# A change to a kernel

A Trainium2 kernel in raw Bass. Each change is traced through the code before it is run; then its result is given, and at the end why.

## The inputs

From the reference program:

~~~python
kernel_name = 'mk_sandwich_d2_jaxref_r8_6951f2'
~~~

The reference program's inputs, by name, type and shape:

~~~text
L0_attn_x: float32 [16, 512, 128]
L0_attn_A: float32 [128]
L0_attn_B: float32 [128, 128]
L0_attn_W: float32 [128, 128]
L0_attn_b: float32 [128]
L0_ffn_n1_w: float32 [128]
L0_ffn_n2_w: float32 [128]
L0_ffn_wq: float32 [128, 128]
L0_ffn_wk: float32 [128, 128]
L0_ffn_wv: float32 [128, 128]
L0_ffn_wo: float32 [128, 128]
L0_ffn_qn_w: float32 [8]
L0_ffn_kn_w: float32 [8]
L0_ffn_gate_w: float32 [4, 128]
L0_ffn_e0_up: float32 [256, 128]
L0_ffn_e0_down: float32 [128, 256]
L0_ffn_e1_w1: float32 [256, 128]
L0_ffn_e1_w2: float32 [256, 128]
L0_ffn_e1_down: float32 [128, 256]
L0_ffn_e2_l1: float32 [256, 128]
L0_ffn_e2_l2: float32 [256, 256]
L0_ffn_e2_l3: float32 [256, 256]
L0_ffn_e2_l4: float32 [128, 256]
L0_ffn_e3_down: float32 [128, 128]
L0_ffn_e3_up: float32 [256, 128]
L0_ffn_e3_out: float32 [128, 256]
L1_attn_Wa_w: float32 [32, 128]
L1_attn_Wa_b: float32 [32]
L1_attn_log_gamma: float32 []
L1_attn_WB_w: float32 [32, 128]
L1_attn_WB_b: float32 [32]
L1_attn_WC_w: float32 [128, 32]
L1_attn_WC_b: float32 [128]
L1_attn_D_skip: float32 [128]
L1_attn_ln_w: float32 [128]
L1_attn_ln_b: float32 [128]
L1_ffn_w_gate: int32 [384, 128]
L1_ffn_w_up: int32 [384, 128]
L1_ffn_w_down: int32 [128, 384]
~~~

## The kernel

This version passes the check below. Parts that the changes do not touch are left out, as marked.

~~~python
import math
from contextlib import ExitStack
import numpy as np
import concourse.bass as bass
from concourse import mybir
F32 = mybir.dt.float32
BF16 = mybir.dt.bfloat16
I32 = mybir.dt.int32
ALU = mybir.AluOpType
ACT = mybir.ActivationFunctionType
AX = mybir.AxisListType
P = 128
B, T, D = 16, 512, 128
NT = T // P
TILES = B * NT
LN_EPS = 1e-5
RMS_EPS = 1.1920929e-07
HEADS, HD = 16, 8
PAIRS = HEADS // 2
GROUP = 4
MASKED = 32
WIDE = D - MASKED
STATE = 32
# ... lines 24 to 35 left out
def constant_table():
# ... lines 37 to 45 left out
    turn = 2 * np.pi * ((n * f) % STATE) / STATE
    alt = (-1.0) ** np.arange(STATE)
    re, im = np.cos(turn), -np.sin(turn)
# ... lines 49 to 62 left out
    put("earlier", np.tile((e[None, :] < e[:, None]).astype(float).reshape(1, 16), (P, 1)))
    return c.astype(np.float32)
def pipeline(eng, depth, *stages, unroll=2):
    lead = -(-(depth + 1) // unroll) * unroll
    def peeled(step):
        for s, work in stages:
            if 0 <= step - s < B:
                work((step - s) // unroll, (step - s) % unroll)
    for step in range(lead):
        peeled(step)
    with eng.Fori(0, (B - lead) // unroll) as i:
        for n in range(unroll):
            for s, work in stages:
                p = (n - s) % unroll
# ... lines 77 to 95 stand in the diff
    return stat.unsqueeze(2).to_broadcast([P, NT, D])
def layer_stats(nc, dve, src, stats, moments):
    for t in range(NT):
        nc.vector.bn_stats(stats[:, t, :], src[:, t, :])
    dve.drain()
# ... lines 101 to 103 left out
def build(nc, io):
    with ExitStack() as whole:
        def sb(name, shape, dt=F32, ctx=whole):
            return ctx.enter_context(nc.sbuf_tensor(name, shape, dt))
        X = sb("X", [P, TILES, D])
        XL = sb("XL", [P, TILES, D])
# ... lines 110 to 112 left out
        bank = [whole.enter_context(nc.psum_tensor(f"bank{n}", [P, 512], F32)) for n in range(8)]
        stack = nc.dram_tensor("qk_parts", (B, 3, 2, P, T), BF16, kind="Internal").ap()
        values = nc.dram_tensor("v_ones", (B, P, NT * HEADS * (HD + 1)), F32, kind="Internal").ap()
        common = dict(scratch=(stack, values), nc=nc, io=io, X=X, XL=XL, const=const, ident=ident, minus_half=minus_half, bank=bank)
        for phase in PHASES:
            with ExitStack() as ctx:
                phase(ctx=ctx, sb=lambda name, shape, dt=F32, ctx=ctx: sb(name, shape, dt, ctx),
                      sem=lambda name, ctx=ctx: ctx.enter_context(nc.semaphore(name)), **common)
# ... lines 121 to 126 left out
def first_layer(nc, io, X, XL, const, ident, minus_half, bank, ctx, sb, sem, scratch):
    BT, WT = sb("s1_BT", [P, P]), sb("s1_WT", [P, P])
    Acol, Arow = sb("s1_A", [P, 1]), sb("s1_Abc", [P, T])
    bias, ones = sb("s1_bias", [1, NT * D]), sb("s1_ones", [1, P])
    stats, moments = sb("s1_stats", [P, NT, 6]), sb("s1_moments", [P, 2, 2, NT, 2])
    ve, rstd = sb("s1_ve", [P, 2, 2, NT]), sb("s1_rstd", [P, 2, 2, NT])
    xl, z = sb("s1_xl", [P, 2, NT, D]), sb("s1_z", [P, 2, NT, D])
# ... lines 134 to 138 left out
    xl_ready, turned, xT_ready, u_ready = sem("s1_xl_ready"), sem("s1_turned"), sem("s1_xT_ready"), sem("s1_u_ready")
# ... lines 140 to 144 left out
    with nc.Block() as block:
        @block.sync
        def _(sp):
            sp.dma_start(const[:, :], io["consts"][:, :]).then_inc(loaded, 16)
            for n in range(4):
                sp.dma_start(X[:, n * PIECE:(n + 1) * PIECE, :], x_dram[:, n * PIECE:(n + 1) * PIECE, :]).then_inc(x_in[n], 16)
                if n == 0:
# ... lines 152 to 154 left out
                    for t in range(NT):
                        sp.dma_start(bias[:, t * D:(t + 1) * D], io["b"].rearrange("(a f) -> a f", a=1)).then_inc(loaded, 16)
        @block.vector
        def _(dve):
# ... lines 159 to 162 left out
            def x_stats(i, p):
                b = 2 * i + p
                if isinstance(b, int):
# ... lines 166 to 169 left out
                layer_stats(nc, dve, tiles(X, b), stats, moments[:, p, 0, :, :])
                nc.vector.tensor_scalar(ve[:, p, 0, :], moments[:, p, 0, :, 1], LN_EPS, None, ALU.add).then_inc(var1, 1)
                dve.drain()
            def normalise(i, p):
                b = 2 * i + p
                dve.wait_ge(rstd1, b + 1)
                dve.wait_ge(turned, counted(b - 1))
                for t in range(NT):
                    last = nc.vector.tensor_scalar(xl[:, p, t, :], X[:, b * NT + t, :], moments[:, p, 0, t, 0:1],
# ... lines 179 to 181 left out
            def scan(i, p):
                b = 2 * i + p
                dve.wait_ge(u_ready, b + 1)
                dve.wait_ge(y_ready, counted(b - 1))
# ... lines 186 to 192 left out
            def normalise_y(i, p):
                b = 2 * i + p
                dve.wait_ge(rstd2, b + 1)
                dve.wait_ge(added, counted(b - 1))
# ... lines 197 to 203 left out
        def _(pool):
# ... lines 205 to 211 left out
            def add(i, p):
                b = 2 * i + p
                pool.wait_ge(z_ready, b + 1)
                nc.gpsimd.tensor_tensor(tiles(X, b), tiles(X, b), z[:, p, :, :], ALU.add).then_inc(added, 1)
            pipeline(pool, STAGES, (4, add), (0, invert_x), (3, invert_y))
        @block.scalar
        def _(act):
            def copy_xT(i, p):
                b = 2 * i + p
                act.wait_ge(turned, b + 1)
                act.wait_ge(u_ready, counted(b - 1))
# ... lines 223 to 225 left out
        def _(pe):
            pe.wait_ge(loaded, LOADS)
            pe.wait_ge(filled, 1)
            def turn(i, p):
                b = 2 * i + p
                pe.wait_ge(xl_ready, b + 1)
                pe.wait_ge(xT_ready, counted(b - 1))
                for t in range(NT):
                    last = nc.tensor.transpose(xT_bank[p][:, t * P:(t + 1) * P], xl[:, p, t, :], ident)
                last.then_inc(turned, 1)
            def project(i, p):
                b = 2 * i + p
                pe.wait_ge(xT_ready, b + 1)
                pe.wait_ge(h_ready, counted(b - 1))
                nc.tensor.matmul(u_bank[p][:, :], BT[:, :], xT[:, p, :], start=True, stop=True).then_inc(u_ready, 1)
            def output(i, p):
                b = 2 * i + p
                pe.wait_ge(h_ready, b + 1)
                pe.wait_ge(z_ready, counted(b - 1))
# ... lines 245 to 249 left out
            pipeline(pe, STAGES, (3, output), (2, project), (1, turn))
ROWS = SLOTS * HD * 2
SHIFTED = ROWS + 6
def qkv_layer(nc, io, X, XL, const, ident, minus_half, bank, ctx, sb, sem, scratch):
    STAGES = 7
    Wq, Wk, Wv = sb("q_Wq", [P, D]), sb("q_Wk", [P, D]), sb("q_Wv", [P, D])
# ... lines 256 to 258 left out
    h, hT = sb("q_h", [P, 2, NT, D]), sb("q_hT", [P, 2, T])
    sq, rroot, qn, rest = sb("q_sq", [P, 2, 2, T]), sb("q_rroot", [P, 2, 2, T]), sb("q_qn", [P, 2, 2, T]), sb("q_rest", [P, 2, 2, T])
# ... lines 261 to 263 left out
    var1, rstd1, h_ready, turned, hT_ready = sem("q_var"), sem("q_rstd"), sem("q_h_ready"), sem("q_turned"), sem("q_hT_ready")
# ... lines 265 to 270 left out
    stack, values = scratch
    with nc.Block() as block:
        @block.sync
        def _(sp):
            for dst, name in ((Wq, "WqT"), (Wk, "WkT"), (Wv, "WvT")):
                sp.dma_start(dst[:, :], io[name][:, :]).then_inc(loaded, 16)
            for n, name in enumerate(("n1_w", "qn_w", "kn_w")):
                sp.dma_start(cols[:, n:n + 1], column(io[name])).then_inc(loaded, 16)
            def store_v(i, p):
                b = 2 * i + p
                sp.wait_ge(v1_ready, b + 1)
                sp.dma_start(values[bass.ds(b, 1), :, :].rearrange("a p n -> (a p) n"),
                             v1[:, p, :, :, :].rearrange("p t h d -> p (t h d)")).then_inc(v_stored[p], 16)
            def store(i, p):
                b = 2 * i + p
                sp.wait_ge(low_ready, b + 1)
                sp.dma_start(stack[bass.ds(b, 1), :, :, :, :].rearrange("a c k r n -> (a r) c k n"),
                             parts[:, p, :, :, :]).then_inc(stored[p], 16)
            pipeline(sp, STAGES, (6, store), (4, store_v))
            for s in stored + v_stored:
                sp.wait_ge(s, B // 2 * 16)
        @block.vector
        def _(dve):
# ... lines 294 to 296 left out
            def x_stats(i, p):
                layer_stats(nc, dve, tiles(X, 2 * i + p), stats, moments[:, p, :, :])
# ... lines 299 to 302 left out
            def normalise(i, p):
                b = 2 * i + p
                dve.wait_ge(rstd1, b + 1)
                dve.wait_ge(turned, counted(b - 1))
                for t in range(NT):
                    nc.vector.tensor_scalar(XL[:, b * NT + t, :], X[:, b * NT + t, :], moments[:, p, t, 0:1], rstd[:, p, 0, t:t + 1],
                                            ALU.subtract, ALU.mult)
                    last = nc.vector.tensor_scalar(h[:, p, t, :], X[:, b * NT + t, :], moments[:, p, t, 0:1], rstd[:, p, 1, t:t + 1],
# ... lines 311 to 319 left out
            def leave(i, p):
                b = 2 * i + p
                dve.wait_ge(high_ready, b + 1)
                dve.wait_ge(low_ready, counted(b - 1))
                nc.vector.tensor_tensor(rest[:, p, :, :], qn[:, p, :, :], parts[:, p, 0, :, :], ALU.subtract).then_inc(rest_ready, 1)
            pipeline(dve, STAGES, (2, normalise), (4, norm), (0, x_stats), (5, leave))
        @block.gpsimd
        def _(pool):
# ... lines 328 to 331 left out
            def low(i, p):
                b = 2 * i + p
                pool.wait_ge(mid_ready, b + 1)
                nc.gpsimd.tensor_tensor(parts[:, p, 2, :, :], rest[:, p, :, :], parts[:, p, 1, :, :], ALU.subtract).then_inc(low_ready, 1)
            pipeline(pool, STAGES, (6, low), (0, invert))
        @block.scalar
        def _(act):
            act.wait_ge(loaded, 96)
            act.wait_ge(filled, 1)
            def copy_hT(i, p):
                b = 2 * i + p
                act.wait_ge(turned, b + 1)
                act.wait_ge(v_ready, counted(b - 1))
                nc.scalar.activation(hT[:, p, :], hT_bank[:, :], ACT.Copy, scale=cols[:, 0:1]).then_inc(hT_ready, 1)
            def squares(i, p):
                b = 2 * i + p
                act.wait_ge(qk_ready, b + 1)
                act.wait_ge(mean_ready, counted(b - 1))
# ... lines 350 to 355 left out
            def roots(i, p):
                b = 2 * i + p
                act.wait_ge(mean_ready, b + 1)
                act.wait_ge(qn_ready, counted(b - 1))
# ... lines 360 to 367 left out
            def mid(i, p):
                act.wait_ge(rest_ready, 2 * i + p + 1)
                nc.scalar.activation(parts[:, p, 1, :, :], rest[:, p, :, :], ACT.Copy).then_inc(mid_ready, 1)
            pipeline(act, STAGES, (6, mid), (4, roots), (3, squares), (5, high), (2, copy_hT))
        @block.tensor
        def _(pe):
            pe.wait_ge(loaded, 96)
            def turn(i, p):
# ... lines 376 to 380 left out
                last.then_inc(turned, 1)
            def project(i, p):
                b = 2 * i + p
                pe.wait_ge(hT_ready, b + 1)
                pe.wait_ge(qn_ready, counted(b - 1))
# ... lines 386 to 398 left out
            pipeline(pe, STAGES, (4, means), (3, project), (2, turn))
SCORE_UNITS = [(0, (h,)) for h in range(4)] + [(1, (h,)) for h in range(4)] + [(2, (0, 1)), (2, (2, 3)), (3, (0, 1, 2, 3))]
MAX_UNITS = [(0, (0, 1, 2, 3)), (1, (0, 1)), (1, (2, 3))] + [(2, (h,)) for h in range(4)] + [(3, (h,)) for h in range(4)]
UNITS = len(SCORE_UNITS)
GROUPS = HEADS // GROUP
SCORES = UNITS * GROUPS
# ... lines 405 to 430 stand in the diff
    V = sb("a_V", [P, 2, NT, HEADS, HD + 1])
    Wo = sb("a_Wo", [P, WIDE])
    identb, maskb = sb("a_identb", [P, P], BF16), sb("a_maskb", [P, P], BF16)
    E = [sb(f"a_E{kt}", [P, GROUP, T - P * kt]) for kt in range(NT)]
    neg = sb("a_neg", [P, NT, 2, PAIRS])
    nb, nr = sb("a_nb", [P, 2, NT, 2, 4], BF16), sb("a_nr", [P, NT, 2, 4])
    nparts = sb("a_nparts", [P, NT, 2, 3, 4])
    shiftT = sb("a_shiftT", [24, T], BF16)
    outT, inv = sb("a_outT", [P, T]), sb("a_inv", [P, NT * GROUP])
    ao, aoT = sb("a_ao", [P, NT, D]), sb("a_aoT", [P, T])
    loaded, prepared, ones_ready = sem("a_loaded"), sem("a_prepared"), sem("a_ones_ready")
    zeroed, pool_zeroed = sem("a_zeroed"), sem("a_pool_zeroed")
# ... lines 443 to 449 stand in the diff
    pool_tick = sem("a_pool_tick")
    score_bank, max_bank, pv_bank, turn_bank, misc_bank = bank[0:3], bank[3:5], bank[5], bank[6], bank[7]
    SCALE = float(HD) ** -0.5
    n_pv = GROUPS * NT
    def stack_count(b, p):
        return ((b + p) // 2 + 1) * 192 if isinstance(b, int) else (b - p) * 96 + 192 * (p + 1)
# ... lines 456 to 475 stand in the diff
        ops.memset(K[ROWS:SHIFTED, p, 1, :, :], 1.0)
        eng.drain()
        return ops.memset(K[ROWS:ROWS + 3, p, 1, :, :], 0.0)
    with nc.Block() as block:
        @block.sync
        def _(sp):
            sp.dma_start(Wo[:, :], io["WoT"][:, :]).then_inc(loaded, 16)
            def load(b, p, hf):
                pairs = slice(4 * hf, 4 * hf + 4)
                if not (isinstance(b, int) and b < 2):
                    sp.wait_ge(score_ready, (b - 2) * SCORES + (hf + 1) * SCORES // 2)
                for par in range(2):
                    src = stack[bass.ds(b, 1), :, :, par * 64:par * 64 + 64, :].rearrange("a c k (d r) n -> (a c) k d r n", r=PAIRS)
                    slot = 0
                    for c in range(3):
                        rows = slice((par * SLOTS + slot) * HD, (par * SLOTS + slot + 3 - c) * HD)
                        sp.dma_start(Q[rows, p, pairs, :],
                                     src[c:c + 1, 0, :, pairs, :].to_broadcast([3 - c, HD, 4, T])).then_inc(stacked[p][hf], 16)
                        sp.dma_start(K[rows, p, par, pairs, :],
                                     src[0:3 - c, 1, :, pairs, :]).then_inc(stacked[p][hf], 16)
                        slot += 3 - c
            def load_v(b, p):
                if not (isinstance(b, int) and b < 2):
                    sp.wait_ge(pv_done, (b - 1) * n_pv)
                sp.dma_start(V[:, p, :, :, :].rearrange("p t h d -> p (t h d)"),
                             values[bass.ds(b, 1), :, :].rearrange("a p n -> (a p) n")).then_inc(v_in[p], 16)
            def shift(m, p, hf):
                sp.wait_ge(shift_copied, 2 * m + hf + 1)
                sp.dma_start(Q[ROWS:SHIFTED, p, 4 * hf:4 * hf + 4, :], shiftT[:, :]).then_inc(shift_in[hf], 16)
            sp.wait_ge(zeroed, 1)
            load(0, 0, 0)
            load(0, 0, 1)
            load_v(0, 0)
            sp.wait_ge(pool_zeroed, 1)
            load(1, 1, 0)
            shift(0, 0, 0)
            load(1, 1, 1)
            load_v(1, 1)
            shift(0, 0, 1)
            with sp.Fori(0, B // 2 - 1) as i:
# ... lines 516 to 523 stand in the diff
        @block.tensor
        def _(pe):
            pe.wait_ge(loaded, 16)
            pe.wait_ge(prepared, 1)
            def step(kind, g, k, b, p):
                m, mp = b + 1, 1 - p
                im = (m - mp) // 2 if isinstance(m, int) else None
                if kind == "score":
# ... lines 532 to 540 stand in the diff
                        last = nc.tensor.matmul(score_bank[n % 3][:, x * wide:(x + 1) * wide], K[0:SHIFTED, p, h % 2, h // 2, kt * P:(kt + 1) * P],
                                                Q[0:SHIFTED, p, h // 2, kt * P:T], start=True, stop=True)
                    last.then_inc(score_ready, 1)
                if kind == "max":
# ... lines 545 to 552 stand in the diff
                        at = x * wide
                        nc.tensor.matmul(max_bank[n % 2][:, at:at + wide], Q[0:ROWS, mp, h // 2, qt * P:(qt + 1) * P],
                                         K[0:ROWS, mp, h % 2, h // 2, 0:wide], start=True, stop=False)
                        last = nc.tensor.matmul(max_bank[n % 2][:, at + wide - P:at + wide], identb[:, :], maskb[:, :],
                                                start=False, stop=True)
# ... lines 558 to 600 stand in the diff
                    if isinstance(b, int) and b < 0 and g == 1:
                        pe.wait_ge(ones_ready, 2)
            run(pe, step)
        @block.scalar
        def _(act):
            def step(kind, g, k, b, p):
                m, mp = b + 1, 1 - p
# ... lines 608 to 630 stand in the diff
        def _(dve):
            nc.vector.memset(K[:, 0, :, :, :].bitcast(F32), 0.0).then_inc(zeroed, 1)
            nc.vector.memset(pv_bank[:, :], 0.0)
            nc.vector.tensor_copy(identb[:, :], ident)
            nc.vector.tensor_copy(maskb[:, :], const_part(const, "mask")).then_inc(prepared, 1)
            shift_rows(nc.vector, dve, 0).then_inc(ones_ready, 1)
            dve.drain()
            def step(kind, g, k, b, p):
                m = b + 1
# ... lines 640 to 648 stand in the diff
                        dst = neg[:, qt, h0 % 2, h0 // 2:h0 // 2 + 1]
                    elif nh == 2:
                        dst = neg[:, qt, 0:2, h0 // 2]
# ... lines 652 to 660 stand in the diff
                    nc.vector.tensor_tensor(ao[:, :, 32 * g:32 * g + 32].rearrange("p t (j d) -> p t j d", d=HD),
                                            o[:, :, 0:HD].rearrange("p (t j) d -> p t j d", t=NT),
                                            inv[:, :].rearrange("p (t j) -> p t j", t=NT).unsqueeze(3).to_broadcast([P, NT, GROUP, HD]),
# ... lines 664 to 671 stand in the diff
        def _(pool):
            nc.gpsimd.memset(K[:, 1, :, :, :].bitcast(F32), 0.0).then_inc(pool_zeroed, 1)
            shift_rows(nc.gpsimd, pool, 1).then_inc(ones_ready, 1)
            pool.drain()
            def step(kind, g, k, b, p):
# ... lines 677 to 690 stand in the diff
                    pool.drain()
                    nc.gpsimd.tensor_copy(nparts[:, :, :, 0, :], nb[:, 0, :, :, :])
                    nc.gpsimd.tensor_tensor(nr[:, :, :, :], src, nb[:, 0, :, :, :], ALU.subtract)
                    pool.drain()
                    nc.gpsimd.tensor_copy(nb[:, 1, :, :, :], nr[:, :, :, :])
                    pool.drain()
                    nc.gpsimd.tensor_copy(nparts[:, :, :, 1, :], nb[:, 1, :, :, :])
                    nc.gpsimd.tensor_tensor(nparts[:, :, :, 2, :], nr[:, :, :, :], nb[:, 1, :, :, :], ALU.subtract).then_inc(nparts_ready, 1)
                    pool.drain()
            run(pool, step)
# ... lines 701 to 707 left out
MOE_TO = {"e0u": "H0", "e1a": "S1", "e1b": "H1", "e2a": "G1", "e3a": "G3", "e2b": "G2", "e3b": "H3", "e2c": "G4"}
MOE_LAST = {0: "H0", 1: "H1", 2: "G4", 3: "H3"}
def expert_layer(nc, io, X, XL, const, ident, minus_half, bank, ctx, sb, sem, scratch):
# ... lines 711 to 719 left out
    xf, z = sb("e_xf", [P, 2, NT, D]), sb("e_z", [P, 2, NT, D])
# ... lines 721 to 727 left out
    names = "var1 rstd1 var2 rstd2 xf_ready turned xfT_ready logits_ready logits_taken diff_ready exp_ready up_ready act_done mul_done out_ready out_taken z_ready added"
    (var1, rstd1, var2, rstd2, xf_ready, turned, xfT_ready, logits_ready, logits_taken, diff_ready, exp_ready, up_ready, act_done,
# ... lines 730 to 736 left out
    def up_free(eng, n, b):
# ... lines 738 to 740 left out
        if name == "e1b":
            eng.wait_ge(mul_done, b + 1)
        else:
            eng.wait_ge(act_done, b * n_act + act_at[name] + 1)
    def made(eng, name, b):
        if name == "H1":
            eng.wait_ge(mul_done, b + 1)
        elif name != "x":
            src = [k for k, v in MOE_TO.items() if v == name][0]
            eng.wait_ge(act_done, b * n_act + act_at[src] + 1)
    with nc.Block() as block:
# ... lines 752 to 761 left out
        def _(pe):
            pe.wait_ge(loaded, LOADS)
            def turn(i, p):
# ... lines 765 to 769 left out
                last.then_inc(turned, 1)
            def score(i, p):
# ... lines 772 to 778 left out
            def experts(i, p, steps):
                b = 2 * i + p
                for step in steps:
                    if step[0] == "up":
                        _, name, src, n_in, n_chunks = step
                        n = up_at[name]
                        up_free(pe, n, b)
                        made(pe, src, b)
                        for c in range(n_chunks):
                            for k in range(n_in):
                                rhs = xfT[:, p, :] if src == "x" else hid[src][:, k, :]
# ... lines 790 to 792 left out
                    else:
                        e = step[1]
# ... lines 795 to 804 left out
            pipeline(pe, STAGES, (3, lambda i, p: experts(i, p, MOE_ORDER[:half])), (2, score),
                     (3, lambda i, p: experts(i, p, MOE_ORDER[half:])), (1, turn))
        @block.scalar
        def _(act):
            act.wait_ge(loaded, LOADS)
            def copy_xfT(i, p):
                b = 2 * i + p
                act.wait_ge(turned, b + 1)
                nc.scalar.activation(xfT[:, p, :], xT_bank[:, :], ACT.Copy, scale=n2w[:, 0:1]).then_inc(xfT_ready, 1)
            def functions(i, p):
                b = 2 * i + p
                for n, (_, name, _, _, n_chunks) in enumerate(MOE_UPS):
                    if name == "e1b":
                        continue
                    act.wait_ge(up_ready, b * n_up + n + 1)
                    dst = hid[MOE_TO[name]]
# ... lines 821 to 824 left out
                    for c in range(n_chunks):
                        last = nc.scalar.activation(dst[:, c, :], up_banks[n % 2][c][:, :], ACT.Silu if name == "e1a" else ACT.Gelu)
# ... lines 827 to 829 left out
        def _(pool):
# ... lines 831 to 842 left out
            def add(i, p):
                b = 2 * i + p
                pool.wait_ge(z_ready, b + 1)
                nc.gpsimd.tensor_tensor(tiles(X, b), tiles(X, b), z[:, p, :, :], ALU.add).then_inc(added, 1)
            pipeline(pool, STAGES, (5, add), (0, invert_x), (2, exponentials), (4, invert_y))
        @block.vector
        def _(dve):
            earlier = const_part(const, "earlier").rearrange("p (i j) -> p i j", i=EXPERTS)
            def f_stats(i, p):
                layer_stats(nc, dve, tiles(XL, 2 * i + p), stats, moments)
# ... lines 853 to 856 left out
            def scale(i, p):
                b = 2 * i + p
                dve.wait_ge(rstd1, b + 1)
                dve.wait_ge(turned, counted(b - 1))
                for t in range(NT):
                    last = nc.vector.tensor_scalar(xf[:, p, t, :], XL[:, b * NT + t, :], rstd[:, p, 0, t:t + 1], None, ALU.mult)
                last.then_inc(xf_ready, 1)
                dve.drain()
            def differences(i, p):
# ... lines 866 to 873 left out
                nc.vector.tensor_reduce(out=top[:, :], in_=lg[:, :, :], axis=AX.X, op=ALU.max)
# ... lines 875 to 878 left out
            def weights(i, p):
                dve.wait_ge(exp_ready, 2 * i + p + 1)
                nc.vector.tensor_reduce(out=top[:, :], in_=pr[:, :, :], axis=AX.X, op=ALU.add)
# ... lines 882 to 895 left out
                nc.vector.tensor_reduce(out=tv[:, :, :], in_=cmp1[:, :, :, :], axis=AX.X, op=ALU.add)
# ... lines 897 to 899 left out
                nc.vector.tensor_reduce(out=top[:, :], in_=tv[:, :, :], axis=AX.X, op=ALU.add)
# ... lines 901 to 914 left out
            def combine(i, p, n_out):
                b, e = 2 * i + p, MOE_OUTS[n_out]
                dve.wait_ge(out_ready, b * EXPERTS + n_out + 1)
                for t in range(NT):
                    acc = XL[:, b * NT + t, MASKED:D]
# ... lines 920 to 923 left out
            def y_stats(i, p):
                layer_stats(nc, dve, tiles(XL, 2 * i + p), stats2, moments2[:, p, :, :])
                nc.vector.tensor_scalar(ve[:, p, 1, :], moments2[:, p, :, 1], LN_EPS, None, ALU.add).then_inc(var2, 1)
                dve.drain()
            def normalise_y(i, p):
                b = 2 * i + p
                dve.wait_ge(rstd2, b + 1)
                dve.wait_ge(added, counted(b - 1))
                for t in range(NT):
                    last = nc.vector.tensor_scalar(z[:, p, t, :], XL[:, b * NT + t, :], moments2[:, p, t, 0:1], rstd[:, p, 1, t:t + 1],
# ... lines 934 to 942 left out
def spectral_layer(nc, io, X, XL, const, ident, minus_half, bank, ctx, sb, sem, scratch):
# ... lines 944 to 950 left out
    A = sb("s3_A", [P, 2, SETS, T])
# ... lines 952 to 958 left out
    xn_ready, turned, xnT_ready, au_ready, au_taken = (sem(f"s3_{x}") for x in ("xn_ready", "turned", "xnT_ready", "au_ready", "au_taken"))
    xnT_bank, a_bank, u_bank = bank[0], bank[1], bank[2]
    LOADS = 16 * (9 + NT)
    with nc.Block() as block:
        @block.sync
        def _(sp):
# ... lines 965 to 971 left out
            for t in range(NT):
                sp.dma_start(out_b[:, t * D:(t + 1) * D], bcast_rows(io["WC_b"])).then_inc(loaded, 16)
        @block.vector
        def _(dve):
# ... lines 976 to 983 left out
            def normalise(i, p):
                b, q = 4 * i + p, p % 2
                dve.wait_ge(rstd1, b + 1)
                dve.wait_ge(turned, counted(b - 1))
# ... lines 988 to 1008 left out
        def _(act):
            act.wait_ge(loaded, LOADS)
            nc.scalar.activation(cols[:, 5:6], cols[:, 4:5], ACT.Sigmoid).then_inc(gamma_ready, 1)
            def copy_xnT(i, p):
                b = 4 * i + p
                act.wait_ge(turned, b + 1)
                act.wait_ge(au_ready, counted(b - 1))
# ... lines 1016 to 1023 left out
        def _(pe):
            pe.wait_ge(loaded, LOADS)
            def turn(i, p):
# ... lines 1027 to 1031 left out
                last.then_inc(turned, 1)
            def project(i, p):
# ... lines 1034 to 1044 left out
    with nc.Block() as block:
# ... lines 1046 to 1061 left out
        def _(act):
            for n in range(4):
                for s in range(SETS):
                    act.wait_ge(spec_ready, 2 * n + s + 1)
                    dst = A[:, n % 2, s, :] if n < 2 else hp_h[:, n % 2, 0, s * T:(s + 1) * T]
                    nc.scalar.activation(dst, bank[2 * n + s][:, :], ACT.Copy).then_inc(spec_taken, 1)
# ... lines 1068 to 1082 left out
        def _(dve):
# ... lines 1084 to 1101 left out
            by_re, by_im, step = by[:, 0, :, :], by[:, 1, :, :], by[:, 2, :, :]
# ... lines 1103 to 1155 left out
    with nc.Block() as block:
        @block.tensor
        def _(pe):
            def states(i, p):
                half = p // 4
                if p % 4 == 0:
                    lhs = slice(half * P, (half + 1) * P)
                    pe.wait_ge(h_taken, counted(2 * i + half - 1))
# ... lines 1164 to 1166 left out
            def output(i, p):
                b, j, half = 8 * i + p, p % 4, p // 4
                pe.wait_ge(h_taken, 2 * i + half + 1)
                pe.wait_ge(y_taken, counted(b - 1))
# ... lines 1171 to 1179 left out
        def _(act):
            def take(i, p):
                half = p // 4
                if p % 4 == 0:
                    act.wait_ge(h_ready, 2 * i + half + 1)
                    act.wait_ge(y_ready, counted(8 * i + 4 * half - 4))
# ... lines 1186 to 1188 left out
        def _(pool):
            def skips(i, p):
                b = 8 * i + p
                pool.wait_ge(y_taken, counted(b - 1))
# ... lines 1193 to 1197 left out
            def add(i, p):
                b = 8 * i + p
                pool.wait_ge(z_ready, b + 1)
                nc.gpsimd.tensor_tensor(tiles(X, b), tiles(X, b), z[:, p % 2, :, :], ALU.add).then_inc(added, 1)
            pipeline(pool, 4, (0, skips), (2, invert), (3, add), unroll=8)
        @block.vector
        def _(dve):
# ... lines 1205 to 1214 left out
            def normalise_y(i, p):
                b, q = 8 * i + p, p % 2
                dve.wait_ge(rstd2, b + 1)
                dve.wait_ge(added, counted(b - 1))
# ... lines 1219 to 1224 left out
def swiglu_layer(nc, io, X, XL, const, ident, minus_half, bank, ctx, sb, sem, scratch):
# ... lines 1226 to 1237 left out
    xl_ready, turned, xT_ready = sem("s4_xl_ready"), sem("s4_turned"), sem("s4_xT_ready")
# ... lines 1239 to 1243 left out
    with nc.Block() as block:
        @block.sync
        def _(sp):
# ... lines 1247 to 1250 left out
            with sp.Fori(0, B) as b:
                sp.wait_ge(added, b + 1)
                sp.dma_start(out_dram[:, bass.ds(b * NT, NT), :], tiles(X, b)).then_inc(stored, 16)
            sp.wait_ge(stored, 16 * B)
        @block.vector
        def _(dve):
# ... lines 1257 to 1267 left out
            def normalise(i, p):
                b = 2 * i + p
                dve.wait_ge(rstd1, b + 1)
                dve.wait_ge(turned, counted(b - 1))
# ... lines 1272 to 1276 left out
            def gate(i, p):
                b = 2 * i + p
                dve.wait_ge(yT_ready, counted(b - 1))
# ... lines 1280 to 1289 left out
            def normalise_y(i, p):
                b = 2 * i + p
                dve.wait_ge(rstd2, b + 1)
                dve.wait_ge(added, counted(b - 1))
# ... lines 1294 to 1300 left out
        def _(pool):
# ... lines 1302 to 1307 left out
            def add(i, p):
                b = 2 * i + p
                pool.wait_ge(z_ready, b + 1)
                nc.gpsimd.tensor_tensor(tiles(X, b), tiles(X, b), z[:, p, :, :], ALU.add).then_inc(added, 1)
            pipeline(pool, STAGES, (5, add), (0, invert_x), (4, invert_y))
        @block.scalar
        def _(act):
            def copy_xT(i, p):
                b = 2 * i + p
                act.wait_ge(turned, b + 1)
                act.wait_ge(up_ready, counted(HC * (b - 1)))
                nc.scalar.activation(xT[:, p, :], xT_bank[:, :], ACT.Copy).then_inc(xT_ready, 1)
            def silus(i, p):
                b = 2 * i + p
                for c in range(HC):
                    act.wait_ge(gate_ready, HC * b + c + 1)
                    act.wait_ge(hid_ready, counted(HC * b + c - 1))
                    nc.scalar.activation(silu[:, (p + c) % 2, :], gate_bank[(p + c) % 2][:, :], ACT.Silu).then_inc(silu_ready, 1)
            def copy_yT(i, p):
                b = 2 * i + p
                act.wait_ge(yT_ready, b + 1)
                act.wait_ge(y_ready, counted(b - 1))
# ... lines 1330 to 1332 left out
        def _(pe):
            pe.wait_ge(scaled, 1)
            def turn(i, p):
# ... lines 1336 to 1340 left out
                last.then_inc(turned, 1)
            def gate_and_up(i, p):
                b = 2 * i + p
                pe.wait_ge(xT_ready, b + 1)
                for c in range(HC):
                    pe.wait_ge(silu_ready, counted(HC * b + c - 1))
                    nc.tensor.matmul(gate_bank[(p + c) % 2][:, :], wg[:, c * P:(c + 1) * P], xT[:, p, :], start=True,
                                     stop=True).then_inc(gate_ready, 1)
                    pe.wait_ge(hid_ready, counted(HC * b + c - 1))
# ... lines 1350 to 1358 left out
            def turn_y(i, p):
                b = 2 * i + p
                pe.wait_ge(yT_copied, b + 1)
                pe.wait_ge(z_ready, counted(b - 1))
# ... lines 1363 to 1366 left out
def load_only(nc, io, X, XL, const, ident, minus_half, bank, ctx, sb, sem, scratch):
    l = sem("lo_in")
    with nc.Block() as block:
        @block.sync
        def _(sp):
            sp.dma_start(const[:, :], io["consts"][:, :]).then_inc(l, 16)
            sp.dma_start(X[:, :, :], io["x"].rearrange("b (t p) f -> p (b t) f", p=P)).then_inc(l, 16)
# ... lines 1374 to 1377 left out
def store_only(nc, io, X, XL, const, ident, minus_half, bank, ctx, sb, sem, scratch):
    out_done = sem("so_out")
    with nc.Block() as block:
        @block.sync
        def _(sp):
            sp.dma_start(io["out"].rearrange("b (t p) f -> p (b t) f", p=P), X[:, :, :]).then_inc(out_done, 16)
# ... lines 1384 to 1422 left out
~~~

## The check

Each version is built for the chip and then run in the instruction-level simulator with its race detector on. The run must end, and the outputs must be finite and agree with the reference within bounds. A version can fail by a data race, a semaphore race, a deadlock, NaN or inf, wrong values, a read of memory that it has not written, or a refusal by the build. The simulator fills memory that was never written with NaN and refuses most reads of bytes that still belong to an earlier tile. The race detector takes semaphore waits and drains, with what follows from them, as order. Queue order serves between TensorE's matmuls and transposes, except in the row-tile case below; on another engine it does not order a compute instruction's write after an earlier compute instruction's read, whatever the distance. It also counts as data races, when nothing orders them, two engines on one PSUM bank and 32-partition quadrant, reads included; two matmuls from different row tiles of one tiling mode into one bank and quadrant; and two Pool instructions in which different Q7 cores both read or both write the same 16 partitions, the cores being counted from each operand's start partition. A wait on an engine's compute instruction covers its earlier compute instructions. Most reads of SBUF or PSUM bytes last written under another tensor's name are refused, padding included.

## Change 1, to the kernel above

~~~diff
--- before.py
+++ after.py
@@ -77,19 +77,23 @@
                 work(i + (lead + n - s - p) // unroll, p)
     for step in range(B, B + depth - 1):
         peeled(step)
+class Linear:
+    def __init__(self, i, per, start, rest=0):
+        self.i, self.per, self.start, self.rest = i, per, start, rest
+    def __add__(self, n):
+        return Linear(self.i, self.per, self.start, self.rest + n)
+    def __sub__(self, n):
+        return self + -n
+    def __mul__(self, n):
+        return Linear(self.i, self.per * n, self.start * n, self.rest * n)
+    def __rmul__(self, n):
+        return self * n
+    __radd__ = __add__
 def counted(n):
+    if isinstance(n, Linear):
+        base = n.i * n.per + n.start if n.start else n.i * n.per
+        return base + n.rest
     return max(n, 0) if isinstance(n, int) else n
-def in_twos(eng, first, second):
-    first(0, 0)
-    with eng.Fori(0, B // 2 - 1) as i:
-        first(i, 1)
-        second(i, 0)
-        first(i + 1, 0)
-        second(i, 1)
-    last = B // 2 - 1
-    first(last, 1)
-    second(last, 0)
-    second(last, 1)
 def tiles(buf, b):
     return buf[:, bass.ds(b * NT, NT), :]
 def per_tile(stat):
@@ -405,26 +409,26 @@
 LAST_OF_TILE = {max(k for k, u in enumerate(SCORE_UNITS) if u[0] == kt): kt for kt in range(NT)}
 def order_of_work():
     for g in range(GROUPS):
+        before, back = (g - 1) % GROUPS, int(g == 0)
         for k in range(UNITS):
-            yield "score", g, k
-            yield "max", g, k
-            if g and k == 1:
-                yield "values", g - 1, 2
-            if g and k == 4:
-                yield "values", g - 1, 3
-            if g and k == 8:
-                yield "turn", g - 1, 0
+            yield "score", g, k, 0
+            yield "max", g, k, 0
+            if k == 1:
+                yield "values", before, 2, back
+            if k == 4:
+                yield "values", before, 3, back
+            if k == 8:
+                yield "turn", before, 0, back
             if k == 7:
-                yield "values", g, 0
+                yield "values", g, 0, 0
             if k == 10:
-                yield "values", g, 1
+                yield "values", g, 1, 0
+            if g == 0 and k == 10:
+                yield "project", 0, 0, 1
+            if g == 1 and k == 1:
+                yield "shift", 1, 0, 1
             if g == 2 and k == 6:
-                yield "shift", 0, 0
-    yield "values", 3, 2
-    yield "values", 3, 3
-    yield "turn", 3, 0
-    yield "project", 0, 0
-    yield "shift", 1, 0
+                yield "shift", 0, 0, 0
 def attention_layer(nc, io, X, XL, const, ident, minus_half, bank, ctx, sb, sem, scratch):
     stack, values = scratch
     Q, K = sb("a_Q", [P, 2, PAIRS, T], BF16), sb("a_K", [P, 2, 2, PAIRS, T], BF16)
@@ -443,7 +447,8 @@
     stacked = [[sem(f"a_stacked{p}{hf}") for hf in range(2)] for p in range(2)]
     v_in = [sem("a_v_in0"), sem("a_v_in1")]
     score_ready, exp_done, kept = sem("a_score_ready"), sem("a_exp_done"), sem("a_kept")
-    max_ready, max_taken, nparts_ready, shift_turned = sem("a_max_ready"), sem("a_max_taken"), sem("a_nparts"), sem("a_shift_turned")
+    max_ready, nparts_ready, shift_turned = sem("a_max_ready"), sem("a_nparts"), sem("a_shift_turned")
+    max_taken = [sem("a_max_taken0"), sem("a_max_taken1")]
     shift_copied, shift_in = sem("a_shift_copied"), [sem("a_shift_in0"), sem("a_shift_in1")]
     pv_done, outT_ready, turned, ao_ready = sem("a_pv_done"), sem("a_outT_ready"), sem("a_turned"), sem("a_ao_ready")
     ao_turned, aoT_ready, wo_ready, wo_taken = sem("a_ao_turned"), sem("a_aoT_ready"), sem("a_wo_ready"), sem("a_wo_taken")
@@ -456,20 +461,25 @@
     def v_count(b, p):
         return (b // 2 + 1) * 16 if isinstance(b, int) else (b - p) * 8 + 16
     def run(eng, step):
+        def around(b, p):
+            for kind, g, k, back in order_of_work():
+                if isinstance(b, int) and (b == B - 1 or b == B) and kind in ("max", "shift") and b + 1 - back >= B:
+                    continue
+                if isinstance(b, int) and (b == 0 and back and kind != "shift" or b == B and not back):
+                    continue
+                step(kind, g, k, b - back, (p + back) % 2)
         for g in range(GROUPS):
             for k in range(UNITS):
                 step("max", g, k, -1, 1)
             if g == 1:
                 step("shift", 0, 0, -1, 1)
-        step("shift", 1, 0, -1, 1)
-        with eng.Fori(0, B // 2 - 1) as i:
+        around(0, 0)
+        around(1, 1)
+        with eng.Fori(1, B // 2 - 1) as i:
             for p in range(2):
-                for kind, g, k in order_of_work():
-                    step(kind, g, k, 2 * i + p, p)
-        for b in (B - 2, B - 1):
-            for kind, g, k in order_of_work():
-                if b < B - 1 or kind not in ("max", "shift"):
-                    step(kind, g, k, b, b % 2)
+                around(Linear(i, 2, p), p)
+        for b in range(B - 2, B + 1):
+            around(b, b % 2)
     def shift_rows(ops, eng, p):
         eng.drain()
         ops.memset(K[ROWS:ROWS + 3, p, 0, :, :], 1.0)
@@ -516,8 +526,8 @@
                 for p in range(2):
                     load(2 * i + p + 2, p, 0)
                     shift(2 * i + p + 1, 1 - p, 0)
+                    load(2 * i + p + 2, p, 1)
                     shift(2 * i + p + 1, 1 - p, 1)
-                    load(2 * i + p + 2, p, 1)
                     load_v(2 * i + p + 2, p)
             shift(B - 1, 1, 0)
             shift(B - 1, 1, 1)
@@ -532,9 +542,8 @@
                     n = g * UNITS + k
                     kt, heads = SCORE_UNITS[k]
                     if k == 0 and g % 2 == 0:
-                        pe.wait_ge(shift_in[g // 2], 16 * (b + 1))
-                    if n >= 3:
-                        pe.wait_ge(exp_done, b * SCORES + n - 2)
+                        pe.wait_ge(shift_in[g // 2], counted(16 * (b + 1)))
+                    pe.wait_ge(exp_done, counted(b * SCORES + n - 2))
                     wide = T - P * kt
                     for x, j in enumerate(heads):
                         h = GROUP * g + j
@@ -545,8 +554,11 @@
                     n = g * UNITS + k
                     qt, heads = MAX_UNITS[k]
                     if k == 0 and g % 2 == 0:
-                        pe.wait_ge(stacked[mp][g // 2], stack_count(b, p))
-                    pe.wait_ge(max_taken, m * SCORES + max(n - 1, 0))
+                        pe.wait_ge(stacked[mp][g // 2], counted(stack_count(b, p)))
+                    if n == 0:
+                        pe.wait_ge(max_taken[1 - mp], counted((m + mp) * (SCORES // 2)))
+                    elif n > 1:
+                        pe.wait_ge(max_taken[mp], counted((m - mp) * (SCORES // 2) + n - 1))
                     wide = P * (qt + 1)
                     for x, j in enumerate(heads):
                         h = GROUP * g + j
@@ -558,43 +570,43 @@
                     last.then_inc(max_ready, 1)
                 if kind == "values":
                     kt = k
-                    pe.wait_ge(kept, b * n_pv + g * NT + kt + 1)
+                    pe.wait_ge(kept, counted(b * n_pv + g * NT + kt + 1))
                     if kt == 0:
-                        pe.wait_ge(outT_ready, b * GROUPS + g)
+                        pe.wait_ge(outT_ready, counted(b * GROUPS + g))
                         if g == 0:
-                            pe.wait_ge(v_in[p], v_count(b, p))
+                            pe.wait_ge(v_in[p], counted(v_count(b, p)))
                     for j in range(GROUP):
                         last = nc.tensor.matmul(pv_bank[32 * j:32 * j + HD + 1, kt * P:T], V[:, p, kt, GROUP * g + j, :], E[kt][:, j, :],
                                                 start=(kt == 0), stop=(kt == NT - 1))
                     last.then_inc(pv_done, 1)
                 if kind == "turn":
-                    pe.wait_ge(outT_ready, b * GROUPS + g + 1)
+                    pe.wait_ge(outT_ready, counted(b * GROUPS + g + 1))
                     if g:
-                        pe.wait_ge(ao_ready, b * GROUPS + g)
+                        pe.wait_ge(ao_ready, counted(b * GROUPS + g))
                     else:
-                        pe.wait_ge(aoT_ready, b)
+                        pe.wait_ge(aoT_ready, counted(b))
                     for t in range(NT):
                         last = nc.tensor.transpose(turn_bank[:, t * P:(t + 1) * P], outT[:, t * P:(t + 1) * P], ident)
                     last.then_inc(turned, 1)
                 if kind == "project":
-                    pe.wait_ge(ao_ready, (b + 1) * GROUPS)
+                    pe.wait_ge(ao_ready, counted((b + 1) * GROUPS))
                     for t in range(NT):
                         last = nc.tensor.transpose(turn_bank[:, t * P:(t + 1) * P], ao[:, t, :], ident)
                     last.then_inc(ao_turned, 1)
-                    pe.wait_ge(aoT_ready, b + 1)
-                    pe.wait_ge(shift_copied, 2 * m if isinstance(b, int) and m == B else 2 * m + 1)
+                    pe.wait_ge(aoT_ready, counted(b + 1))
+                    pe.wait_ge(shift_copied, counted(2 * m if isinstance(b, int) and m == B else 2 * m + 1))
                     for t in range(NT):
                         last = nc.tensor.matmul(misc_bank[:, t * WIDE:(t + 1) * WIDE], aoT[:, t * P:(t + 1) * P], Wo[:, :],
                                                 start=True, stop=True)
                     last.then_inc(wo_ready, 1)
                 if kind == "shift":
-                    pe.wait_ge(nparts_ready, 2 * m + g + 1)
+                    pe.wait_ge(nparts_ready, counted(2 * m + g + 1))
                     if g == 0:
-                        pe.wait_ge(shift_copied, 2 * m)
+                        pe.wait_ge(shift_copied, counted(2 * m))
                     elif isinstance(b, int) and b < 0:
                         pe.wait_ge(shift_copied, 1)
                     else:
-                        pe.wait_ge(wo_taken, b + 1)
+                        pe.wait_ge(wo_taken, counted(b + 1))
                     for t in range(NT):
                         last = nc.tensor.transpose(misc_bank[0:24, t * P:(t + 1) * P], nparts[:, t, :, :, :].rearrange("p a r c -> p (a r c)"), ident)
                     last.then_inc(shift_turned, 1)
@@ -608,23 +620,22 @@
                 if kind == "score":
                     n = g * UNITS + k
                     kt, heads = SCORE_UNITS[k]
-                    act.wait_ge(score_ready, b * SCORES + n + 1)
-                    if g:
-                        act.wait_ge(pv_done, b * n_pv + (g - 1) * NT + kt + 1)
+                    act.wait_ge(score_ready, counted(b * SCORES + n + 1))
+                    act.wait_ge(pv_done, counted(b * n_pv + (g - 1) * NT + kt + 1))
                     wide = T - P * kt
                     nc.scalar.activation(E[kt][:, heads[0]:heads[-1] + 1, :],
                                          score_bank[n % 3][:, 0:len(heads) * wide].rearrange("p (h q) -> p h q", q=wide),
                                          ACT.Exp, scale=SCALE).then_inc(exp_done, 1)
                 if kind == "values" and k == NT - 1:
-                    act.wait_ge(pv_done, b * n_pv + g * NT + NT)
-                    act.wait_ge(turned, b * GROUPS + g)
+                    act.wait_ge(pv_done, counted(b * n_pv + g * NT + NT))
+                    act.wait_ge(turned, counted(b * GROUPS + g))
                     nc.scalar.activation(outT[:, :], pv_bank[:, :], ACT.Copy).then_inc(outT_ready, 1)
                 if kind == "project":
-                    act.wait_ge(ao_turned, b + 1)
+                    act.wait_ge(ao_turned, counted(b + 1))
                     nc.scalar.activation(aoT[:, :], turn_bank[:, :], ACT.Copy).then_inc(aoT_ready, 1)
                 if kind == "shift":
-                    act.wait_ge(shift_turned, 2 * m + g + 1)
-                    act.wait_ge(shift_in[1 - g], 16 * m if g == 0 else 16 * (m + 1))
+                    act.wait_ge(shift_turned, counted(2 * m + g + 1))
+                    act.wait_ge(shift_in[1 - g], counted(16 * m if g == 0 else 16 * (m + 1)))
                     nc.scalar.activation(shiftT[:, :], misc_bank[0:24, :], ACT.Copy).then_inc(shift_copied, 1)
             run(act, step)
         @block.vector
@@ -640,9 +651,9 @@
                 if kind == "max":
                     n = g * UNITS + k
                     qt, heads = MAX_UNITS[k]
-                    dve.wait_ge(max_ready, m * SCORES + n + 1)
+                    dve.wait_ge(max_ready, counted(m * SCORES + n + 1))
                     if k == 0:
-                        dve.wait_ge(nparts_ready, 2 * m)
+                        dve.wait_ge(nparts_ready, counted(2 * m))
                     wide, h0, nh = P * (qt + 1), GROUP * g + heads[0], len(heads)
                     src = max_bank[n % 2][:, 0:nh * wide].rearrange("p (h q) -> p h q", q=wide)
                     if nh == 1:
@@ -652,9 +663,9 @@
                     else:
                         dst = neg[:, qt, :, h0 // 2:h0 // 2 + 2].rearrange("p r a -> p a r")
                         src = src.rearrange("p (a r) q -> p a r q", r=2)
-                    nc.vector.tensor_reduce(out=dst, in_=src, axis=AX.X, op=ALU.max, negate=True).then_inc(max_taken, 1)
+                    nc.vector.tensor_reduce(out=dst, in_=src, axis=AX.X, op=ALU.max, negate=True).then_inc(max_taken[(p + 1) % 2], 1)
                 if kind == "turn":
-                    dve.wait_ge(turned, b * GROUPS + g + 1)
+                    dve.wait_ge(turned, counted(b * GROUPS + g + 1))
                     o = turn_bank[:, :].rearrange("p (n c) -> p n c", c=32)
                     nc.vector.reciprocal(inv[:, :], o[:, :, HD])
                     dve.drain()
@@ -664,8 +675,8 @@
                                             ALU.mult).then_inc(ao_ready, 1)
                     dve.drain()
                 if kind == "project":
-                    dve.wait_ge(wo_ready, b + 1)
-                    dst = XL[:, bass.ds(b * NT, NT), MASKED:D]
+                    dve.wait_ge(wo_ready, counted(b + 1))
+                    dst = XL[:, bass.ds(counted(b * NT), NT), MASKED:D]
                     nc.vector.tensor_tensor(dst, misc_bank[:, 0:NT * WIDE].rearrange("p (t f) -> p t f", t=NT), dst, ALU.add).then_inc(wo_taken, 1)
             run(dve, step)
         @block.gpsimd
@@ -677,14 +688,14 @@
                 m = b + 1
                 if kind == "score" and k in LAST_OF_TILE:
                     kt = LAST_OF_TILE[k]
-                    pool.wait_ge(exp_done, b * SCORES + g * UNITS + k + 1)
+                    pool.wait_ge(exp_done, counted(b * SCORES + g * UNITS + k + 1))
                     pool.sem_inc(pool_tick, 1)
                     nc.gpsimd.affine_select(out=E[kt][:, :, 0:P], in_=E[kt][:, :, 0:P], compare_op=ALU.is_ge, fill=0.0, base=0,
                                             pattern=[[0, GROUP], [1, P]], channel_multiplier=-1).then_inc(kept, 1)
                 if kind == "max" and g % 2 == 1 and k == UNITS - 1:
                     hf = g // 2
-                    pool.wait_ge(max_taken, m * SCORES + (g + 1) * UNITS)
-                    pool.wait_ge(shift_turned, 2 * m + hf)
+                    pool.wait_ge(max_taken[1 - p], counted((m - (1 - p)) * (SCORES // 2) + (g + 1) * UNITS))
+                    pool.wait_ge(shift_turned, counted(2 * m + hf))
                     pool.sem_inc(pool_tick, 1)
                     src = neg[:, :, :, 4 * hf:4 * hf + 4]
                     nc.gpsimd.tensor_copy(nb[:, 0, :, :, :], src)
~~~

### Trace

1. Hunks, in order.
 - Helpers: `in_twos` goes; `Linear` arrives; `counted` lowers it.
 - `order_of_work` yields a fourth field `back`. Values 2, 3 and turn of group 3, project and shift 1 move into the next batch's walk.
 - `max_taken` becomes two semaphores.
 - `run` gets `around`, called for 0, 1, a loop over i=1..6, then 14, 15, 16.
 - SP: `load(...,1)` now precedes `shift(...,1)`.
 - TensorE: waits wrapped in `counted`; the score wait on `exp_done` loses `if n >= 3`; `max_taken` waits are split.
 - ScalarE: the `pv_done` wait loses `if g`.
 - VectorE and Pool: waits wrapped; the `max_taken` index follows parity; the `XL` offset goes through `counted`.

2. `Linear`. For p=1, back=1, i=1: `Linear(1,2,1) - 1` has per 2, start 1, rest -1, value 2. `b * SCORES` scales all three fields. `16 * (b + 1)` uses `__rmul__`. `stack_count` takes its non-int branch, `(b - p) * 96 + 192 * (p + 1)`, which is Linear-only arithmetic. The `XL` offset at p=0, back=1, i=1 is 8 - 4 = 4, in bounds. For ints, `counted` clamps at 0. Whether a left-out line still calls `in_twos` is not printed. The arithmetic is sound.

3. `around` at the ends. b=0: back items are skipped except shift 1 with b=-1, m=0. b=15: max and shift 0 give 16 >= 16 and are skipped; shift 1 gives 15 and runs for m=15. b=16: only back items run, with b=15, and shift 1 is skipped. Loop trips cover 2..13. Every unit occurs once.

4. `max_taken`. For m even, mp=0: n=0 waits `[1]` >= 22m, which is m/2 batches of 44. For m odd, n=0 waits `[0]` >= 22(m+1), which is (m+1)/2 batches. So all of the previous batch is reduced before n=0, and that covers n=1 too. For n>1 the wait is the same-parity total plus n-1, so unit n-2 is done, the last user of `max_bank[n % 2]`. VectorE increments `[(p + 1) % 2]`, which is mp. Closed by these counts.

5. `ones_ready`. The wait for 2 sat in shift 1 of m=0, formerly before the first score, and is now at g=1, k=1 of `around(0)`. Do scores of b=0 read K rows ROWS:SHIFTED unordered? Those rows for p=0 are VectorE memsets, issued before its first `tensor_reduce`. The prologue's `max_taken[0]` waits on TensorE cover earlier VectorE work. Parity 1, written by Pool, is read first at b=1, after the wait. Ordered.

6. Could SP deadlock? Iteration b: load(b+2,0) needs 22 scores of b; shift(b+1,0) needs the copy in `around(b)` at g=2, k=6; load(b+2,1) needs all scores of b; shift(b+1,1) needs the copy in `around(b+1)` at g=1, k=1; load_v(b+2) needs values of b, finished in `around(b+1)` at g=0, k=4. Each is reached without that DMA. Max of m=b+2 at g=0 in `around(b+1)` needs only load(b+2,0), and at g=2 load(b+2,1), both already issuable. No cycle.

7. `misc_bank`. Shift 0 of m=b is copied first; project of b-1 waits `shift_copied` >= 2b+1; shift 1 of m=b waits `wo_taken` >= b; shift 0 of b+1 waits `shift_copied` >= 2b+2. For the last project, 2m=32 equals all the copies. Each writer waits for the previous reader.

8. E and `pv_bank`. An exp at g=0 waits `pv_done` >= 16b-4+kt+1, the previous batch's group 3, tile kt. Values kt 0 waits `outT_ready` >= 4b+g, and the copy stands at k=4, before values 0 at k=7. Good for every kt.

9. `score_bank[n % 3]` across batches. The wait is `pe.wait_ge(exp_done, counted(b * SCORES + n - 2))`. Inside one batch, n reuses the bank of n-3, and the wait demands n-2 units done, 0..n-3: exact. But n restarts at 0 each batch, and SCORES = 11*4 = 44, with 44 % 3 = 2. Does the rotation continue over the boundary? The last units are n=41 in bank 2, n=42 in bank 0, n=43 in bank 1. The next batch's n=0 writes bank 0, last used by n=42, two units earlier rather than three.
   At b=1, n=0: the wait is `exp_done` >= 44-2 = 42, so units 0..41 are done. Unit 42's exp, the reader of bank 0, is the 43rd increment and is not demanded. At n=1: the wait is 43, so units 0..42 are done, yet bank 1's reader is unit 43. At n=2: the wait is 44, and bank 2 was free already.

10. Does another wait order ScalarE's exp of unit 42 before the score at n=0? Before it, TensorE has `shift_in[0]` >= 32, from the copy at g=2, k=6, which ScalarE issues long before unit 42. The last item of `around(0)`, values 1 of group 3, waits `kept` >= 14: Pool's mask for kt=1, k=7, after exp of n=40. Score n=43 waits 41. Max units before score n=0 wait on VectorE reductions that take nothing from these exps, and their `stacked` waits reach back only to earlier work. Nothing covers unit 42. The old order ended each batch with values 2 and 3 of group 3, whose `kept` needs unit 43 exponentiated, followed by turn and project; those waits justified skipping n<3. They have moved behind the scores at n=0 and n=1 (values 2 comes after score and max k=1).

11. What this means on the chip: ScalarE reads bank 0 over all partitions while TensorE writes all 128 partitions of that bank. The Trainium skill's PSUM page says two engines on one bank and quadrant at once raise a collision without any arbitration by hardware. The rule here also counts it when no order exists. It appears first between batches 0 and 1, in unrolled code, and then at every boundary.

12. Weighing. Counts, parities and the SP order hold, with no cycle or illegal operand seen in the printed lines. The one fault is steps 9 and 10: the score matmul at n=0 (bank 0) and n=1 (bank 1) is not ordered after the exp of units 42 and 43. The missing order does not depend on the schedule. Wrong values could follow from an overwritten bank, but the unordered access is met first. The forecast is a data race on a PSUM bank.

Verdict before the run: it fails with a data race (chance of passing: 4 in 100).

### Result

The version failed with a data race.

~~~text
PsumBankConflict: PSUM bank conflict (core 0): PE WRITE(bank0) and the earlier Activation READ(bank0) both use PSUM bank 0, partitions 0-31, and nothing orders them: the earlier instruction is Activation instruction #209 and engine PE is only synchronized with Activation instructions through #208.
Prior Instruction I-5418 : ACT Activation wait:S[a_pv_done]>=11 out=[dt.float32@a_E2_set+512:[[1024, 128], [1, 512]]] in=[dt.float32@bank0_set:[[512, 128], [1, 512]], 0, 0.3535533905932738, 0] func=ActivationFunctionType.Exp  update:S[a_exp_done]++1
Current Instruction I-2884 :  PE Matmult wait:S[a_exp_done]>=42 out=[dt.float32@bank0_set:[[512, 128], [1, 512]]] in=[dt.bfloat16@a_Q_set+4096:[[8192, 102], [1, 512]], dt.bfloat16@a_K_set+8192:[[16384, 102], [1, 128]]] start_tensor_calc=True stop_tensor_calc=True tile_size=(128, 128) tile_position=(0, 0)  update:S[a_score_ready]++1
~~~

## Trying a fix

Steps 9 and 10 found this fault: the PE write to `bank0` waits `a_exp_done` >= 42, which is 1 * 44 + 0 - 2. The earlier ScalarE read is the exp of unit 42, the 43rd increment. Unit 0 must demand 44b - 1 and unit 1 must demand 44b; later units keep n - 2.

~~~diff
--- before.py
+++ after.py
@@ -544,5 +544,5 @@
                     if k == 0 and g % 2 == 0:
                         pe.wait_ge(shift_in[g // 2], counted(16 * (b + 1)))
-                    pe.wait_ge(exp_done, counted(b * SCORES + n - 2))
+                    pe.wait_ge(exp_done, counted(b * SCORES + n - (1 if n < 2 else 2)))
                     wide = T - P * kt
                     for x, j in enumerate(heads):
~~~

At each boundary unit 0 waits for 44b - 1 exps and unit 1 for 44b, so units 42 and 43 have left banks 0 and 1; batch 0 clamps to 0. Those exps need only values 2 and 3 of group 2, which TensorE issues earlier, so no cycle arises. `max_bank` has an even period of 44 and its own full wait. What remains is the risk of a later ordering fault in the rearranged walk that the first conflict hid; a recount of E, `misc_bank`, `turn_bank` and `nparts` shows none. Chance of passing: 89 in 100.

The patched version passed the check.

The run confirms the cure in the simulator; the patched version was not run on a chip. Units 0 and 1 now wait for exactly their banks' last readers, which gives up only the unordered overlap at the boundary. For the forecast's "need only values 2 and 3 of group 2": those exps also wait on `score_ready` for their own scores, which TensorE issued earlier, so no cycle follows. No other printed place needs mending.

## Why change 1 failed

The check and the Trainium skill's PSUM page keep two engines off one bank and quadrant unless something orders them. Before the change, "values" 2 and 3 of group 3 stood in their own batch's walk, ahead of the next batch's first score, and their `kept` waits protected the unwaited first scores.

On a chip the PSUM page gives no arbitration: a `PSUM_COLLISION` error and mostly wrong reads when the two overlap, near the edge of the overlap even without the error. That overlap was not run.

The trace in hindsight. The forecast was right. Step 9 decided it with the bank rotation across the boundary, and step 10 ruled out the other waits and named the moved `kept` waits. The message shows the n=0 case; the n=1 case has no message of its own, but the patched version raises that wait too, and no run tested it alone. The patched version keeps the rest of the change, so the doubts over `max_taken`, `ones_ready`, SP order, `misc_bank` and E (steps 4 to 8) raised no failure in the check. Step 2 left open whether an unprinted line calls `in_twos`; the build went through.

To carry over. When work that closed an iteration is moved into the next one, list the waits it carried, and recompute every ring-slot wait across the boundary. Where the slot index restarts at 0 each iteration and the unit count (here 44) is not a multiple of the ring size (here 3), the distance used inside an iteration does not hold across it.
